# A change to a kernel

A Trainium2 kernel in raw Bass. Each change is traced through the code before it is run; then its result is given, and at the end why.

## The inputs

From the reference program:

~~~python
kernel_name = 'mk_conv_attn_hybrid_d2_conv_nhwc256_r2_33e697'
~~~

The reference program's inputs, by name, type and shape:

~~~text
x: float32 [4, 32, 32, 128]
L0_conv_W_up: float32 [512, 128]
L0_conv_conv_w: float32 [256, 1, 4]
L0_conv_conv_b: float32 [256]
L0_conv_Wq: float32 [64, 4, 4]
L0_conv_Wk: float32 [64, 4, 4]
L0_conv_Wv: float32 [64, 4, 4]
L0_conv_W_i: float32 [8, 768]
L0_conv_b_i: float32 [8]
L0_conv_W_f: float32 [8, 768]
L0_conv_b_f: float32 [8]
L0_conv_norm_w: float32 [256]
L0_conv_skip: float32 [256]
L0_conv_W_down: float32 [128, 256]
L1_attn_fc_w: float32 [128, 128]
L1_attn_fc_b: float32 [128]
L1_attn_score_w: float32 [128]
L1_ffn_Wr: float32 [128, 8]
L1_ffn_br: float32 [8]
L1_ffn_ln_g: float32 [8, 128]
L1_ffn_ln_b: float32 [8, 128]
L1_ffn_W1: float32 [8, 128, 512]
L1_ffn_b1: float32 [8, 512]
L1_ffn_W2: float32 [8, 512, 128]
L1_ffn_b2: float32 [8, 128]
~~~

## The kernel

This version passes the check below. Parts that the changes do not touch are left out, as marked.

~~~python
from contextlib import ExitStack
import concourse.bass as bass
from concourse import mybir
ALU = mybir.AluOpType
ACT = mybir.ActivationFunctionType
AX = mybir.AxisListType
F32 = mybir.dt.float32
BF16 = mybir.dt.bfloat16
I32 = mybir.dt.int32
U32 = mybir.dt.uint32
P = 128
B = 4
C = 128
S = 1024
T = S // P
N = B * P
TOK = B * S
INNER = 256
HALVES = INNER // P
NH = 8
DH = INNER // NH
HPH = NH // HALVES
DE = DH + 1
BH = B * NH
# ... lines 25 to 43 left out
def bc(ap, axis, n):
    shape = list(ap.shape)
    shape.insert(axis, n)
    return ap.unsqueeze(axis).broadcast_to(shape)
class Ring:
# ... lines 49 to 51 left out
    ORDER = ([(n, "next") for n in NEXT_X]
             + [(n, "late") for n in ("y0", "y1", "down0", "down1", "hnT", "fc", "score")]
             + [("z0", "now"), ("z1", "now")] + [(n, "next") for n in NEXT_K]
             + [("tT", "late"), ("logit", "late")] + [(n, "next") for n in NEXT_U] + [("count", "late")])
# ... lines 56 to 61 stand in the diff
        self.base["end"] = self.base["last"] + len(self.names["last"])
        assert prologue % 2 == 0 and len(self.names["first"]) % 2 == 0 and self.per % 2 == 0
    def pick(self, *stages):
        return [n for n, stage in self.ORDER if stage in stages]
    def use(self, t, name):
        kind = {0: "first", T - 1: "last", T: "end"}.get(t, "middle") if isinstance(t, int) else "middle"
        n = self.base[kind] + self.names[kind].index(name)
        return n % 2, (n // 2 + (t - 1) * (self.per // 2) if kind == "middle" else n // 2)
def block_kernel(nc, a, out):
    ctx = ExitStack()
    with ctx:
# ... lines 73 to 77 left out
        def sem(name):
            if name not in sems:
                sems[name] = ctx.enter_context(nc.semaphore(name))
            return sems[name]
        xs = nc.dram_tensor("expert_rows", [E * REGION + ROWS, XW], F32).ap()
        y2 = nc.dram_tensor("expert_out", [2 * TOK, C], F32).ap()
# ... lines 84 to 90 left out
        before = sb("before", [P, P], BF16)
        ones_b = sb("ones_b", [P, P], BF16)
        headmask = sb("headmask", [P, HPH, DE])
        pick = sb("pick", [96, NH, B], BF16)
        neghead = sb("neghead", [96, NH], BF16)
# ... lines 96 to 103 left out
        hsum = sb("hsum", [96, NH], BF16)
# ... lines 105 to 111 left out
        wgT = sb("wgT", [P, 6, 2 * NH])
        kg = sb("kg", [P, HALVES, P + 2 * NH])
        mg = sb("mg", [P, HALVES, 2 * NH])
# ... lines 115 to 129 left out
        x_tok = sb("x_tok", [P, B, T, C])
        xT = sb("xT", [C, B, S])
# ... lines 132 to 142 left out
        qT = sb("qT", [P, HALVES, B, P])
        qpT = sb("qpT", [P, HALVES, B, P])
        kT = sb("kT", [P, HALVES, B, P])
        ktok = sb("ktok", [P, B, INNER])
        vext = sb("vext", [P, B, NH, DE])
        vs = sb("vs", [P, B, NH, DE])
        gates = sb("gates", [P, 2, B, NH])
# ... lines 150 to 163 left out
        gtok = sb("gtok", [P, 2, B, NH])
# ... lines 165 to 167 left out
        KV = sb("KV", [P, HALVES * B, HPH * DE])
        KVm = sb("KVm", [P, HALVES * B, HPH * DE])
# ... lines 170 to 176 left out
        hn = sb("hn", [P, B, NH, DH])
# ... lines 178 to 229 left out
        def over(buf, lo, *shape):
            flat = buf[:] if len(buf.shape) == 2 else buf[:].rearrange(
                {3: "p a b -> p (a b)", 4: "p a b c -> p (a b c)", 5: "p a b c d -> p (a b c d)"}[len(buf.shape)])
            n = 1
            for d in shape[1:]:
                n *= d
            v = flat[0:shape[0], lo:lo + n]
            if len(shape) == 3:
                return v.rearrange("p (a b) -> p a b", a=shape[1])
            if len(shape) == 4:
                return v.rearrange("p (a b c) -> p a b c", a=shape[1], b=shape[2])
            return v
        wup_n = over(hn, 0, P, 4, C)
        wdn_n = over(hn, 4 * C, C, INNER)
        fcw_n = over(hn, 4 * C + INNER, C, C)
        bdT = over(dd, 0, P, 3, HALVES, P)
        wg_n = over(dsq, 0, 2 * NH, 3 * INNER)
        lngb_n = over(dsq, 3 * INNER, 2 * E, C)
        b1n = over(xrow, 0, E, F)
        bparts = over(xrow.bitcast(BF16), 2 * F, E, 3, C)
        past = over(qT, 0, 1, MOE_TILES, E)
        ina = over(kT, 0, 1, MOE_TILES, E)
        rowt = over(cacc, 0, 1, MOE_TILES, E)
        xin = [over(vs, 0, P, 4, SUBS, XW), over(vext, 0, P, 4, SUBS, XW)]
        hidT = [over(sz, 0, P, FK, ROWS), over(sx, 0, P, FK, ROWS)]
        yout = over(yT, 0, P, OUTS, SUBS, C)
# ... lines 256 to 263 stand in the diff
        pO = [pb(f"pO{i}", [P, 512]) for i in range(2)]
        PRO = ([f"x{i}" for i in range(8)] + ["wup", "wdn", "fcw", "bd0", "bd1", "gate", "lnT"]
               + ["gmean", "gvar", "geffx", "geffm"] + ["b1"]
               + Ring.NEXT_X + Ring.NEXT_K + Ring.NEXT_U)
        ring = Ring(len(PRO))
        def use(t, name):
            if t is None:
                n = PRO.index(name)
                return n % 2, n // 2
            return ring.use(t, name)
        def claim(eng, t, name):
            bank, n = use(t, name)
            if not (isinstance(n, int) and n == 0):
                eng.wait_ge(sem(f"general{bank}_read"), n)
            return pG[bank], sem(f"general{bank}_written")
        def arrived(eng, t, name):
            bank, n = use(t, name)
            eng.wait_ge(sem(f"general{bank}_written"), n + 1)
            return pG[bank], sem(f"general{bank}_read")
# ... lines 283 to 285 left out
        def wait_apart(eng, semaphore, value):
            eng.wait_ge(semaphore, value)
            if not isinstance(value, int):
# ... lines 289 to 298 left out
        def _(sp):
            for b in range(B):
                for h in range(2):
                    sp.dma_start(x_tok[:, b, 4 * h:4 * h + 4, :],
                                 x_d[b, 512 * h:512 * h + 512, :].rearrange("(t p) c -> p t c", p=P)
                                 ).then_inc(sem(f"x_loaded{b}{h}"), 16)
            with nc.allow_non_contiguous_dma(reason="small weights, once"):
# ... lines 306 to 318 left out
                ] + [(bif[NH * b:NH * b + NH, k:k + 1], g(("L0_conv_b_i", "L0_conv_b_f")[k], "(h a) -> h a", a=1))
                     for b in range(B) for k in range(2)]:
                    sp.dma_start(dst, src).then_inc(sem("vectors_loaded"), 16)
            sp.dma_start(w1[:, :, :], a["L1_ffn_W1"].rearrange("e d f -> d e f")).then_inc(sem("w1_loaded"), 16)
            for e in range(E):
                sp.dma_start(w2[:, e, :, :], a["L1_ffn_W2"][e].rearrange("(k p) d -> p k d", p=P)
                             ).then_inc(sem("w2_loaded"), 16)
            sp.wait_ge(sem("bparts_made"), 1)
            for k in range(3):
                sp.dma_start(b2p[k:k + 1, :, :], bparts[:, k:k + 1, :]).then_inc(sem("b2p_made"), 16)
            sp.wait_ge(sem("tails_known"), 1)
            sp.wait_ge(sem("pool_tables_made"), 1)
            for e in range(E):
                row = sp.value_load(tailrow[0:1, e:e + 1], min_val=0, max_val=E * REGION - ROWS)
                sp.dma_start(xs[bass.ds(row, ROWS), :].rearrange("(j p) c -> p j c", p=P), bc(tail[:, :], 1, SUBS)
                             ).then_inc(sem("tails_written"), 16)
            sp.dma_start(xs[E * REGION:E * REGION + ROWS, :].rearrange("(j p) c -> p j c", p=P),
                         bc(tail[:, :], 1, SUBS)).then_inc(sem("tails_written"), 16)
            sp.wait_ge(sem("tails_written"), 16 * (E + 1))
            for k in range(2):
                for b in range(B):
                    sp.wait_ge(sem(f"scattered{k}{b}"), 16 * T)
            sp.wait_ge(sem("table_made"), 1)
            def load(i, u):
                row = sp.value_load(firstrow[0:1, bass.ds(i, 1)], min_val=0, max_val=E * REGION)
                sp.dma_start(xin[u // 4][:, u % 4], xs[bass.ds(row, ROWS), :].rearrange("(j p) c -> p j c", p=P)
# ... lines 345 to 347 left out
            with sp.Fori(1, ROUNDS) as r:
                for u in range(UNROLL):
                    sp.wait_ge(sem(f"y_sent{u}"), 16 * SUBS * r)
                    load(r * UNROLL + u, u)
# ... lines 352 to 361 stand in the diff
                for dst, src in [
                    (wup_n[:, :, :], g("L0_conv_W_up", "(o p) c -> p o c", p=P)),
                    (wdn_n[:, :], g("L0_conv_W_down")),
                    (fcw_n[:, :], g("L1_attn_fc_w")),
# ... lines 366 to 368 left out
                    (wg_n[0:NH, :], g("L0_conv_W_i")),
                    (wg_n[NH:2 * NH, :], g("L0_conv_W_f")),
                ]:
                    act.dma_start(dst, src).then_inc(sem("matrices_loaded"), 16)
            for i in range(8):
                bank, read = arrived(act, None, f"x{i}")
                nc.scalar.activation(xT[:, i // 2, 512 * (i % 2):512 * (i % 2) + 512], bank[:, :],
                                     ACT.Copy).then_inc(read, 1)
            bank, read = arrived(act, None, "wup")
            nc.scalar.activation(wupT[:, :, :].rearrange("p o c -> p (o c)"), bank[:, :], ACT.Copy).then_inc(read, 1)
            bank, read = arrived(act, None, "wdn")
            nc.scalar.activation(wdnT[:, :, :].rearrange("p o c -> p (o c)"), bank[:, 0:256],
                                 ACT.Copy).then_inc(read, 1)
            bank, read = arrived(act, None, "fcw")
# ... lines 383 to 392 left out
            def xm_copy(t, src):
                for f in range(HALVES):
                    bank, read = arrived(act, src, f"xm{f}")
# ... lines 396 to 398 left out
            def qkv(t, src):
                for b in range(B):
                    bank, read = arrived(act, src, f"k{b}")
                    if b == 0 and not (isinstance(t, int) and t == 0):
                        act.wait_ge(sem("state_summed"), t)
                    nc.scalar.activation(ktok[:, b, :].rearrange("p (f c) -> p f c", f=2),
# ... lines 405 to 409 left out
                    bank, read = arrived(act, src, f"v{b}")
                    nc.scalar.activation(vext[:, b, :, 0:DH], bank[:, 0:INNER].rearrange("p (h d) -> p h d", h=NH),
                                         ACT.Copy).then_inc(read, 1)
            def qkv2(t, src):
                bank, read = arrived(act, src, "gateT")
# ... lines 415 to 424 left out
                for n, (name, dst) in enumerate([("q0", qT[:, 0]), ("q1", qT[:, 1]), ("kT0", kT[:, 0]), ("kT1", kT[:, 1])]):
                    bank, read = arrived(act, src, name)
                    nc.scalar.activation(dst.rearrange("p b i -> p (b i)"), bank[:, :], ACT.Copy,
                                         scale=DH ** -0.5 if n < 2 else 1.0).then_inc(read, 1)
            def qkv3(t, src):
# ... lines 430 to 437 left out
                bank, read = arrived(act, src, "gtok")
                if not (isinstance(t, int) and t == 0):
                    act.wait_ge(sem("norm_taken"), 2 * t)
                nc.scalar.activation(gtok[:, 0].rearrange("p b h -> p (b h)"), bank[:, 0:BH],
                                     ACT.Copy).then_inc(sem("gscale_ready"), 1)
                nc.scalar.activation(gtok[:, 1].rearrange("p b h -> p (b h)"), bank[:, BH:2 * BH],
                                     ACT.Copy).then_inc(read, 1)
            def exps(t, h):
                act.wait_ge(sem("exponents_ready"), NH * t + h + 1)
                if not (isinstance(t, int) and t == 0 and h < 2):
                    act.wait_ge(sem("weighted"), NH * t + h - 1)
                nc.scalar.activation(D[:, h % 2].rearrange("p b i -> p (b i)"), pA[h % 2][:, :], ACT.Exp
                                     ).then_inc(sem("decay_ready"), 1)
            def out_copy(t, f):
                act.wait_ge(sem("half_ready"), 2 * t + f + 1)
                if not (isinstance(t, int) and t == 0):
# ... lines 454 to 457 left out
            def attn1(t, s):
                bank, read = arrived(act, t, "hnT")
                nc.scalar.activation(hnmT[:, :, :].rearrange("p b i -> p (b i)"), bank[:, :], ACT.Copy
                                     ).then_inc(read, 1)
            def attn1b(t, s):
                bank, read = arrived(act, t, "fc")
# ... lines 464 to 468 left out
            def attn3(t, s):
                bank, read = arrived(act, t, "tT")
                nc.scalar.activation(xtT[:, :, :].rearrange("p b i -> p (b i)"), bank[:, :], ACT.Copy
                                     ).then_inc(read, 1)
            def attn4(t, s):
                act.wait_ge(sem("pex_ready"), s + 1)
                nc.scalar.activation(pex[:, :, :], pex[:, :, :], ACT.Exp).then_inc(sem("pex_exp"), 1)
# ... lines 476 to 481 left out
            def silu_z(t):
                for f in range(HALVES):
                    bank, read = arrived(act, t, f"z{f}")
                    nc.scalar.activation(sz[:, f].rearrange("p b i -> p (b i)"), bank[:, :], ACT.Silu
                                         ).then_inc(read, 1)
            def step(t):
                first, last = (isinstance(t, int) and t == 0), (isinstance(t, int) and t == T - 1)
# ... lines 489 to 497 left out
                if not first:
                    attn1(t, t - 1)
                exps(t, 6)
                if not first:
# ... lines 502 to 507 left out
                if not first:
# ... lines 509 to 513 left out
                if not first:
# ... lines 515 to 542 left out
            for t in range(T):
                act.wait_ge(sem("sum_done"), t + 1)
                act.dma_start(out_d[:, t * P:(t + 1) * P, :].rearrange("b p c -> p b c"),
                              x_tok[:, :, t, :]).then_inc(sem("stored"), 16)
            act.wait_ge(sem("stored"), 16 * T)
        @block.tensor
        def _(pe):
# ... lines 550 to 562 left out
            bank, written = claim(pe, None, "wdn")
# ... lines 564 to 566 left out
            bank, written = claim(pe, None, "fcw")
            tr(bank[:, 0:C], fcw_n[:, :], ident[:, :]).then_inc(written, 1)
            pe.wait_ge(sem("bdT_made"), 6)
            for f in range(HALVES):
                bank, written = claim(pe, None, f"bd{f}")
# ... lines 572 to 574 left out
            bank, written = claim(pe, None, "gate")
# ... lines 576 to 578 left out
            bank, written = claim(pe, None, "lnT")
            pe.wait_ge(sem("vectors_loaded"), 16 * 20)
            tr(bank[:, 0:2 * E], lngb_n[:, :], ident[0:16, 0:16]).then_inc(written, 1)
            bank, written = claim(pe, None, "gmean")
            pe.wait_ge(sem("gstats_done"), B)
            mm(bank[:, 0:B], avg4[:, :], gmv[:, :, 0], start=True, stop=True).then_inc(written, 1)
            bank, written = claim(pe, None, "gvar")
            pe.wait_ge(sem("gvar_in"), 1)
            mm(bank[:, 0:B], avg4[:, :], gv[:, :], start=True, stop=True).then_inc(written, 1)
            bank, written = claim(pe, None, "geffx")
            taken(pe, None, "gate")
# ... lines 590 to 593 left out
            bank, written = claim(pe, None, "geffm")
# ... lines 595 to 597 left out
            bank, written = claim(pe, None, "b1")
# ... lines 599 to 601 left out
            def up(t, src, lo, names):
                for f in range(HALVES):
                    bank, written = claim(pe, src, names[f])
                    if isinstance(t, int):
                        rhs = xT[:, :, P * t:P * t + P]
                    else:
                        rhs = xT[:, :, bass.ds(t * P, P)]
                    mm(bank[:, :], wupT[:, lo + f, :], rhs, start=True, stop=True).then_inc(written, 1)
            def qkv(t, src):
# ... lines 611 to 613 left out
                for b in range(B):
                    bank, written = claim(pe, src, f"k{b}")
# ... lines 616 to 622 left out
                    bank, written = claim(pe, src, f"v{b}")
# ... lines 624 to 626 left out
            def qkv2(t, src):
                bank, written = claim(pe, src, "gateT")
# ... lines 629 to 631 left out
                for w, names in ((0, ("q0", "q1")), (1, ("kT0", "kT1"))):
                    for f in range(HALVES):
                        bank, written = claim(pe, src, names[f])
                        mm(bank[:, :], bd[:, w, f, :], xact[:, f].rearrange("p b i -> p (b i)"),
                           start=True, stop=True).then_inc(written, 1)
            def qkv3(t, src):
                for f in range(HALVES):
                    bank, written = claim(pe, src, f"uq{f}")
# ... lines 640 to 643 left out
                bank, written = claim(pe, src, "gtok")
# ... lines 645 to 648 left out
            def head(t, h):
                f, q = h // HPH, DH * (h % HPH)
                if not (isinstance(t, int) and t == 0 and h < 2):
                    pe.wait_ge(sem("decay_ready"), NH * t + h - 1)
                A = pA[h % 2]
                mm(A[:, :], parts[:, 0, :], bc(pick[:, h, :], 2, P), start=True, stop=False)
# ... lines 655 to 657 left out
                if not (isinstance(t, int) and t == 0 and h < 2):
                    pe.wait_ge(sem("weighted"), NH * t + h - 1)
                for b in range(B):
                    last = mm(pS[h % 2][:, P * b:P * b + P], kT[q:q + DH, f, b, :], qT[q:q + DH, f, b, :],
                              start=True, stop=True)
                last.then_inc(sem("scores_ready"), 1)
            def from_state(t, f):
                if not (isinstance(t, int) and t == 0 and f == 0):
                    pe.wait_ge(sem("half_copied"), 4 * t + 2 * f)
                for b in range(B):
                    mm(pO[b // 2][:, (b % 2) * HPH * DE:(b % 2 + 1) * HPH * DE], qpT[:, f, b, :],
                       KVm[:, f * B + b, :], start=(b % 2 == 0), stop=False, skip_group_check=True)
            def values(t, h):
                pe.wait_ge(sem("weighted"), NH * t + h + 1)
# ... lines 672 to 677 left out
            def state(t):
                pe.wait_ge(sem("vs_ready"), t + 1)
                for b in range(B):
                    bank = (pA + pS)[b]
                    for f in range(HALVES):
                        last = mm(bank[:, f * HPH * DE:(f + 1) * HPH * DE], ktok[:, b, P * f:P * f + P],
                                  vs[:, b, HPH * f:HPH * f + HPH, :].rearrange("p h d -> p (h d)"),
                                  start=True, stop=True)
                last.then_inc(sem("state_summed"), 1)
            def attn1(t, s):
                bank, written = claim(pe, t, "hnT")
                pe.wait_ge(sem("h1_ready"), B * s + B)
                for b in range(B):
                    last = tr(bank[:, P * b:P * b + P], hnm[:, b, :], ident[:, :])
                last.then_inc(written, 1)
            def attn1b(t, s):
                bank, written = claim(pe, t, "fc")
# ... lines 695 to 697 left out
            def attn2(t, s):
                bank, written = claim(pe, t, "score")
                taken(pe, t, "fc")
# ... lines 701 to 703 left out
            def attn3(t, s):
                bank, written = claim(pe, t, "tT")
# ... lines 706 to 708 left out
                last.then_inc(written, 1)
            def attn3b(t, s):
                bank, written = claim(pe, t, "logit")
                taken(pe, t, "tT")
# ... lines 713 to 720 stand in the diff
                for b in range(B):
                    for b2 in range(b + 1, B):
                        mm(bank[:, E * b2:E * b2 + E], ones_b[:, :], selb[:, b, :], start=False, stop=False,
                           skip_group_check=True)
                    last = mm(bank[:, B * E:B * E + E], ones_b[:, :], selb[:, b, :], start=False, stop=(b == B - 1),
                              skip_group_check=True)
                last.then_inc(written, 1)
            def turn_heads(t, s):
                for f in range(HALVES):
                    bank, written = claim(pe, t, f"y{f}")
                    pe.wait_ge(sem("hn_ready"), 2 * s + f + 1)
                    for b in range(B):
                        last = tr(bank[:, P * b:P * b + P],
                                  hn[:, b, HPH * f:HPH * f + HPH, :].rearrange("p h d -> p (h d)"), ident[:, :])
                    last.then_inc(written, 1)
            def down(t, s):
                for k in range(2):
                    bank, written = claim(pe, t, f"down{k}")
# ... lines 739 to 751 left out
            def begin(t):
                pe.wait_ge(sem("parts_ready"), t + 1)
                if not (isinstance(t, int) and t == 0):
                    pe.wait_ge(sem("state_taken"), HALVES * B * t)
                head(t, 0)
            def step(t):
                first, last = (isinstance(t, int) and t == 0), (isinstance(t, int) and t == T - 1)
                if first:
# ... lines 760 to 764 left out
                pe.wait_ge(sem("state_ready"), t + 1)
# ... lines 766 to 769 left out
                if not first:
# ... lines 771 to 773 left out
                if not first:
# ... lines 775 to 780 left out
                if not first:
                    attn1(t, t - 1)
                head(t, 6)
                values(t, 5)
                if not first:
                    attn1b(t, t - 1)
                head(t, 7)
                values(t, 6)
                if not first:
# ... lines 790 to 798 stand in the diff
                    attn3(t, t - 1)
                    attn3b(t, t - 1)
                if not last:
# ... lines 802 to 814 stand in the diff
            attn4(T, T - 1)
            def turn_in(r, u):
                pe.wait_ge(sem(f"rows_loaded{u}"), 16 * (r + 1))
                if not (isinstance(r, int) and r == 0 and u < 2):
# ... lines 819 to 822 left out
            def hidden(r, u):
                i = UNROLL * r + u
                pe.wait_ge(sem("inputs_ready"), i + 1)
                if not (isinstance(r, int) and r == 0 and u < 2):
# ... lines 827 to 833 left out
            def result(r, u):
                i = UNROLL * r + u
                pe.wait_ge(sem("gelu_done"), i + 1)
                if not (isinstance(r, int) and r == 0 and u < 2):
# ... lines 838 to 845 left out
            def round_(r, more):
                for u in range(UNROLL):
# ... lines 848 to 854 left out
                    elif not (isinstance(r, int) and r == 0):
# ... lines 856 to 864 left out
        def _(dve):
# ... lines 866 to 874 left out
            chain(v.memset(KV[:, :, :], 0.0))
            chain(v.memset(mhalf[:, :], -0.5))
            chain(v.memset(eones[:, :], 1.0))
            v.memset(KVm[:, :, :], 0.0).then_inc(sem("state_ready"), 1)
            for i in range(8):
                bank, n = use(None, f"x{i}")
                dve.wait_ge(sem(f"general{bank}_read"), n + 1)
                v.bn_stats(gst[:, i // 2, i % 2, :], xT[:, i // 2, 512 * (i % 2):512 * (i % 2) + 512]
# ... lines 883 to 888 left out
            for w in range(3):
                for f in range(HALVES):
                    v.tensor_tensor(bdT[:, w, f, :].rearrange("p (n d) -> p n d", d=4),
                                    block4[:, :].rearrange("p (n d) -> p n d", d=4),
                                    bc(wqkv_n[:, w, f, :], 1, 32), ALU.mult).then_inc(sem("bdT_made"), 1)
            for f in range(HALVES):
                bank, read = arrived(dve, None, f"bd{f}")
                v.tensor_copy(bd[:, :, f, :], bank[:, 0:3 * P].rearrange("p (w c) -> p w c", w=3)).then_inc(read, 1)
            bank, read = arrived(dve, None, "gate")
            v.tensor_copy(wgT[:, :, :].rearrange("p j g -> p (j g)"), bank[:, 0:96]).then_inc(read, 1)
            bank, read = arrived(dve, None, "lnT")
            v.tensor_copy(lngbT[:, :], bank[:, 0:2 * E]).then_inc(read, 1)
            bank, read = arrived(dve, None, "gmean")
# ... lines 902 to 906 left out
            bank, read = arrived(dve, None, "gvar")
            v.tensor_scalar(gr[:, :], bank[:, 0:B], GN_EPS, None, ALU.add).then_inc(read, 1)
            dve.wait_ge(sem("gr_done"), 1)
            for b in range(B):
                v.tensor_scalar(xT[:, b, :], xT[:, b, :], gm[:, b:b + 1], gr[:, b:b + 1], ALU.subtract, ALU.mult
                                ).then_inc(sem("xn_ready"), 1)
            bank, read = arrived(dve, None, "geffx")
            chain(v.tensor_copy(kg[:, 0, P:P + 16], bank[:, 0:16]))
            v.tensor_copy(kg[:, 1, 0:16], bank[:, 16:32]).then_inc(read, 1)
            bank, read = arrived(dve, None, "geffm")
# ... lines 917 to 922 left out
            bank, read = arrived(dve, None, "b1")
# ... lines 924 to 930 left out
            def halo(t, f):
                if isinstance(t, int) and t == 0:
# ... lines 933 to 945 left out
            def gate(t, src):
                taken(dve, src, "gateT")
                if isinstance(t, int) and t == 0:
                    v.memset(rcar[:, 0:1], NEG).then_inc(sem("gate_chain"), 1)
                else:
                    v.tensor_copy(rcar[:, 0:1], gc[:, 1, P - 1:P]).then_inc(sem("gate_chain"), 1)
                v.tensor_scalar(fmin[:, :], gpre[:, 1, :], 0.0, None, ALU.min
                                ).then_inc(sem("gate_chain"), 1)
                dve.wait_ge(sem("fln_done"), t + 1)
                dve.wait_ge(sem("gate_chain"), 10 * t + 2)
                v.tensor_tensor_scan(lc[:, :], fmin[:, :], fabs[:, :], lcar[:, 0:1], ALU.add, ALU.subtract
                                     ).then_inc(sem("gate_chain"), 1)
                dve.wait_ge(sem("gate_chain"), 10 * t + 3)
                v.tensor_copy(lcar[:, :], lc[:, P - 1:P]).then_inc(sem("gate_chain"), 1)
                v.tensor_tensor(gc[:, 0, :], gpre[:, 0, :], lc[:, :], ALU.subtract).then_inc(sem("g_done"), 1)
                dve.wait_ge(sem("g_done"), t + 1)
                dve.wait_ge(sem("gate_chain"), 10 * t + 4)
                v.tensor_tensor_scan(gc[:, 1, :], gc[:, 0, :], gc[:, 0, :], rcar[:, 0:1], ALU.max, ALU.max
                                     ).then_inc(sem("c_ready"), 1)
                dve.wait_ge(sem("c_ready"), t + 1)
                v.tensor_scalar(rcar[:, 1:2], gc[:, 1, P - 1:P], -1.0, None, ALU.mult).then_inc(sem("r_end_ready"), 1)
                v.tensor_tensor(fmin[:, :], lc[:, :], gc[:, 1, :], ALU.add).then_inc(sem("m_ready"), 1)
                v.tensor_copy(parts[0:BH], gc[:, :, :]).then_inc(sem("gate_chain"), 1)
                dve.wait_ge(sem("gate_chain"), 10 * t + 5)
                v.tensor_tensor(r1[:, :, :], gc[:, :, :], parts[0:BH], ALU.subtract).then_inc(sem("gate_chain"), 1)
                dve.wait_ge(sem("gate_chain"), 10 * t + 6)
                v.tensor_copy(parts[BH:2 * BH], r1[:, :, :]).then_inc(sem("gate_chain"), 1)
                v.tensor_copy(gmid[:, :, :], r1[:, :, :]).then_inc(sem("gate_chain"), 1)
                dve.wait_ge(sem("gate_chain"), 10 * t + 8)
                v.tensor_tensor(r2[:, :, :], r1[:, :, :], gmid[:, :, :], ALU.subtract).then_inc(sem("gate_chain"), 1)
                dve.wait_ge(sem("gate_chain"), 10 * t + 9)
                v.tensor_copy(parts[2 * BH:3 * BH], r2[:, :, :]).then_inc(sem("gate_chain"), 1)
                dve.wait_ge(sem("gate_chain"), 10 * t + 10)
                v.tensor_tensor(cexp[:, :, :], bc(parts[:, 1, :], 1, B), bc(ofbatch[:, :], 2, P), ALU.mult
                                ).then_inc(sem("parts_ready"), 1)
            def qprime(t, src):
                for f in range(HALVES):
                    bank, read = arrived(dve, src, f"uq{f}")
                    taken(dve, src, f"q{f}")
                    v.tensor_tensor(qpT[:, f].rearrange("p b i -> p (b i)"), qT[:, f].rearrange("p b i -> p (b i)"),
                                    bank[:, :], ALU.mult).then_inc(sem("qp_ready"), 1)
                    v.tensor_copy(decay[:, f, :], bank[:, :].rearrange("p (b i) -> p b i", b=B)[:, :, P - 1]
                                  ).then_inc(read, 1)
            def weigh(t, h):
                dve.wait_ge(sem("decay_ready"), NH * t + h + 1)
                dve.wait_ge(sem("scores_ready"), NH * t + h + 1)
                v.tensor_tensor(PT[:, h % 2].rearrange("p b i -> p (b i)"), pS[h % 2][:, :],
                                D[:, h % 2].rearrange("p b i -> p (b i)"), ALU.mult).then_inc(sem("weighted"), 1)
            def new_state(t):
                dve.wait_ge(sem("state_summed"), t + 1)
                for b in range(B):
                    for f in range(HALVES):
                        v.scalar_tensor_tensor(KV[:, f * B + b, :], KV[:, f * B + b, :], decay[:, f, b:b + 1],
                                               (pA + pS)[b][:, f * HPH * DE:(f + 1) * HPH * DE],
                                               ALU.mult, ALU.add).then_inc(sem("state_taken"), 1)
            def norm_a(t, f):
# ... lines 1002 to 1015 left out
                v.tensor_tensor(dd[:, f].rearrange("p b h d -> p (b h) d"), num.rearrange("p b h d -> p (b h) d"),
                                bc(mu[:, f].rearrange("p b h -> p (b h)"), 2, DH), ALU.subtract
                                ).then_inc(sem("norm_read"), 1)
            def norm_b(t, f):
                dve.wait_ge(sem("dsq_done"), 2 * t + f + 1)
                v.tensor_reduce(var[:, f], dsq[:, f], AX.X, ALU.add).then_inc(sem("norm_chain"), 1)
                dve.wait_ge(sem("norm_chain"), 8 * (2 * t + f) + 6)
                v.tensor_tensor(var[:, f], var[:, f], rr[:, f], ALU.mult).then_inc(sem("norm_chain"), 1)
                dve.wait_ge(sem("norm_chain"), 8 * (2 * t + f) + 7)
                v.tensor_tensor(var[:, f], var[:, f], rr[:, f], ALU.mult).then_inc(sem("norm_chain"), 1)
                dve.wait_ge(sem("norm_chain"), 8 * (2 * t + f) + 8)
                v.tensor_scalar(var[:, f], var[:, f], 1.0 / DH, LN_EPS, ALU.mult, ALU.add).then_inc(sem("var_c"), 1)
            def norm2(t, f):
# ... lines 1029 to 1031 left out
                v.tensor_tensor(hn[:, :, HPH * f:HPH * f + HPH, :], dd[:, f], bc(rr[:, f], 3, DH), ALU.mult
                                ).then_inc(sem("hn_ready"), 1)
            def gated(t, s, f):
                bank, read = arrived(dve, t, f"y{f}")
# ... lines 1036 to 1041 left out
            def row(t, b):
                if isinstance(t, int):
                    return x_tok[:, b, t, :]
                return x_tok[:, b, bass.ds(t, 1), :].rearrange("p a c -> p (a c)")
            def xtok(t, k):
                if isinstance(t, int):
                    return x_tok[:, 2 * k:2 * k + 2, t, :]
                return x_tok[:, 2 * k:2 * k + 2, bass.ds(t, 1), :].rearrange("p b a c -> p b (a c)")
            def residual(t, s):
                for k in range(2):
                    bank, read = arrived(dve, t, f"down{k}")
                    v.tensor_tensor(x1[:, 2 * k:2 * k + 2, :], xtok(s, k), bank[:, 0:2 * C].rearrange(
                        "p (b c) -> p b c", b=2), ALU.add).then_inc(read, 1)
                taken(dve, t, "down0")
                taken(dve, t, "down1")
                for b in range(B):
                    v.bn_stats(st1[:, b, :], x1[:, b, :]).then_inc(sem("residual_chain"), 1)
                for b in range(B):
                    wait_apart(dve, sem("residual_chain"), 2 * B * s + b + 1)
                    v.bn_aggr(mv1[:, b, :], st1[:, b, :]).then_inc(sem("residual_chain"), 1)
                dve.wait_ge(sem("residual_chain"), 2 * B * s + 2 * B)
                v.tensor_scalar(rs1[:, :], mv1[:, :, 1], LN_EPS, None, ALU.add).then_inc(sem("var1_ready"), 1)
            def attn1(t, s):
                dve.wait_ge(sem("rs1_ready"), s + 1)
                for b in range(B):
                    v.tensor_scalar(hnm[:, b, :], x1[:, b, :], mv1[:, b, 0:1], rs1[:, b:b + 1], ALU.subtract,
                                    ALU.mult).then_inc(sem("h1_ready"), 1)
            def attn2(t, s):
                bank, read = arrived(dve, t, "score")
# ... lines 1071 to 1075 left out
                v.tensor_tensor(wat[:, :, :], bc(esc[:, :], 1, B), bc(emax[:, :], 2, B), ALU.subtract
# ... lines 1077 to 1079 left out
            def attn3(t, s):
# ... lines 1081 to 1087 left out
                v.tensor_tensor(wat[:, :, :], wat[:, :, :], bc(wsum[:, :], 2, B), ALU.mult).then_inc(sem("softmax_chain"), 1)
# ... lines 1089 to 1104 left out
            def attn4(t, s):
                dve.wait_ge(sem("rs3_ready"), s + 1)
                for b in range(B):
                    v.tensor_scalar(xt[:, b, :], row(s, b), mv3[:, b, 0:1], rs3[:, b:b + 1], ALU.subtract,
                                    ALU.mult).then_inc(sem("xt_ready"), 1)
                v.tensor_tensor(v2[:, :], rs3[:, :], rs3[:, :], ALU.mult).then_inc(sem("variance_chain"), 1)
                dve.wait_ge(sem("variance_chain"), 2 * s + 1)
                v.tensor_tensor(v2[:, :], v2[:, :], mv3[:, :, 1], ALU.mult).then_inc(sem("variance_chain"), 1)
                dve.wait_ge(sem("variance_chain"), 2 * s + 2)
                v.tensor_scalar(v2[:, :], v2[:, :], LN_EPS, None, ALU.add).then_inc(sem("v2_ready"), 1)
            def attn5(t, s):
                bank, read = arrived(dve, t, "logit")
                v.tensor_tensor(lg[:, :, :], bank[:, 0:B * E].rearrange("p (b e) -> p b e", b=B), bc(brb[:, :], 1, B),
                                ALU.add).then_inc(read, 1)
                taken(dve, t, "logit")
                v.tensor_reduce(lmax[:, :], lg[:, :, :], AX.X, ALU.max).then_inc(sem("rank_chain"), 1)
                other = bc(lg[:, :, :], 2, E)
                own = bc(lg[:, :, :], 3, E)
                v.tensor_tensor(cmp[:, :, :, :], other, own, ALU.is_gt).then_inc(sem("rank_chain"), 1)
                v.tensor_tensor(ceq[:, :, :, :], other, own, ALU.is_equal).then_inc(sem("rank_chain"), 1)
                dve.wait_ge(sem("rank_chain"), 6 * s + 1)
                v.tensor_tensor(pex[:, :, :], lg[:, :, :], bc(lmax[:, :], 2, E), ALU.subtract
                                ).then_inc(sem("pex_ready"), 1)
                dve.wait_ge(sem("rank_chain"), 6 * s + 3)
                v.tensor_tensor(ceq[:, :, :, :].rearrange("p b e f -> p b (e f)"),
                                ceq[:, :, :, :].rearrange("p b e f -> p b (e f)"),
                                bc(lower8[:, :, :].rearrange("p e f -> p (e f)"), 1, B), ALU.mult
                                ).then_inc(sem("rank_chain"), 1)
                dve.wait_ge(sem("rank_chain"), 6 * s + 4)
                v.tensor_tensor(cmp[:, :, :, :], cmp[:, :, :, :], ceq[:, :, :, :], ALU.add).then_inc(sem("rank_chain"), 1)
                dve.wait_ge(sem("rank_chain"), 6 * s + 5)
                v.tensor_reduce(rank[:, :, :], cmp[:, :, :, :], AX.X, ALU.add).then_inc(sem("rank_chain"), 1)
                dve.wait_ge(sem("rank_chain"), 6 * s + 6)
# ... lines 1138 to 1145 stand in the diff
                v.tensor_tensor(offs[:, :], offs[:, :], bank[:, B * E:B * E + E], ALU.add).then_inc(read, 1)
                dve.wait_ge(sem("pex_exp"), s + 1)
                dve.wait_ge(sem("oh_done"), 2 * s + 2)
                v.tensor_tensor(tmpk[:, :, :, :].rearrange("p k b e -> p k (b e)"),
                                oh[:, :, :, :].rearrange("p k b e -> p k (b e)"),
                                bc(pex[:, :, :].rearrange("p b e -> p (b e)"), 1, 2), ALU.mult
# ... lines 1152 to 1158 left out
                if not (isinstance(s, int) and s == 0):
# ... lines 1160 to 1163 left out
                v.tensor_tensor(xrow[:, :, :, C].rearrange("p b k -> p k b"), wk[:, :, :], bc(wks[:, :], 1, 2),
# ... lines 1165 to 1169 left out
                for b in range(B):
                    v.tensor_scalar(xrow[:, b, :, 0:C], bc(xt[:, b, :], 1, 2), rs4[:, b:b + 1], None, ALU.mult
                                    ).then_inc(sem("row_part"), 1)
                v.tensor_tensor(tmpk[:, :, :, :].rearrange("p k b e -> p k (b e)"),
                                oh[:, :, :, :].rearrange("p k b e -> p k (b e)"),
                                bc(pos[:, :, :].rearrange("p b e -> p (b e)"), 1, 2), ALU.mult
# ... lines 1176 to 1186 left out
            gate(0, None)
            qprime(0, None)
            dve.wait_ge(sem("b2p_made"), 48)
            chain(v.tensor_copy(offs[:, :], region0[:, :]))
            def step(t):
                first, last = (isinstance(t, int) and t == 0), (isinstance(t, int) and t == T - 1)
                weigh(t, 0)
                if not first:
                    norm2(t - 1, 0)
                    norm2(t - 1, 1)
                weigh(t, 1)
                weigh(t, 2)
                if not first:
# ... lines 1200 to 1244 stand in the diff
            attn5(T, T - 1)
            attn6(T, T - 1)
            taken(dve, T, "count")
            chain(v.tensor_copy(tailrow[:, :], offs[0:1, :]))
# ... lines 1249 to 1255 left out
            tile_i = bc(til[:, :], 2, E)
            chain(v.tensor_tensor(past[:, :, :], bc(tend[:, :], 1, MOE_TILES), tile_i, ALU.is_le))
# ... lines 1258 to 1260 left out
            chain(v.tensor_tensor(ina[:, :, :], bc(tbeg[:, :], 1, MOE_TILES), tile_i, ALU.is_le))
            chain(v.tensor_tensor(ina[:, :, :], ina[:, :, :], past[:, :, :], ALU.subtract))
            chain(v.tensor_tensor(rowt[:, :, :], tile_i, bc(tbeg[:, :], 1, MOE_TILES), ALU.subtract))
            chain(v.tensor_scalar(rowt[:, :, :], rowt[:, :, :], float(ROWS), None, ALU.mult))
            chain(v.tensor_tensor(rowt[:, :, :], rowt[:, :, :], bc(region0[0:1, :], 1, MOE_TILES), ALU.add))
# ... lines 1266 to 1282 left out
            def y_out(r, u):
                i = UNROLL * r + u
                dve.wait_ge(sem("result_ready"), i + 1)
                if not (isinstance(r, int) and r == 0 and u < OUTS):
# ... lines 1287 to 1291 left out
            def round_(r, more):
                packed = dve.value_load(ahead[0:1, bass.ds(r, 1)], min_val=0, max_val=E ** UNROLL - 1)
                for u in range(UNROLL):
# ... lines 1295 to 1301 left out
                    elif not (isinstance(r, int) and r == 0):
# ... lines 1303 to 1305 left out
            chain(v.tensor_tensor(digits[:, :, :], shifted, bc(power[:, :], 1, ROUNDS), ALU.mult))
# ... lines 1307 to 1313 left out
            round_(0, True)
            with dve.Fori(1, ROUNDS - 1) as r:
                round_(r, True)
# ... lines 1317 to 1327 stand in the diff
            g = nc.gpsimd
            made = [0]
            def chain(ins):
                made[0] += 1
# ... lines 1332 to 1348 left out
            chain(g.memset(headmask[:, :, :], 1.0))
            hm = headmask[:, :, :]
# ... lines 1351 to 1353 left out
            for k in range(3):
                chain(select(pick[BH * k:BH * k + BH, :, :], [[1, NH], [NH, B]], ALU.not_equal, 1.0, 0, -1))
            chain(g.memset(spread[:, :, :, :, :], 0.0))
            for f in range(HALVES):
                chain(select(spread[:, f], [[NH, B], [1, HPH], [0, DH]], ALU.not_equal, 1.0, HPH * f, -1))
# ... lines 1359 to 1363 left out
            for h in range(2, NH):
# ... lines 1365 to 1383 left out
            def values_scaled(t):
                w = gtok[:, 0].rearrange("p b h -> p (b h)")
                g.tensor_tensor(vs[:, :, :, :].rearrange("p b h d -> p (b h) d"),
                                vext[:, :, :, :].rearrange("p b h d -> p (b h) d"), bc(w, 2, DE), ALU.mult
                                ).then_inc(sem("vs_ready"), 1)
# ... lines 1389 to 1392 left out
            def rsqrt(ap, n, ready, count, done):
                pool.wait_ge(sem(ready), count)
                g.tensor_tensor(ap, ap, mhalf[:, 0:n], ALU.pow).then_inc(sem(done), 1)
            def scatter(s):
                wait_apart(pool, sem("slots_ready"), s + 1)
                wait_apart(pool, sem("row_part"), (2 + B) * (s + 1))
                for k in range(2):
                    for b in range(B):
                        g.indirect_dma_start(
                            xs, bass.IndirectOffsetOnAxis(slot[:, k, b:b + 1].bitcast(U32), 0), xrow[:, b, k, :], None
                        ).then_inc(sem(f"scattered{k}{b}"), 16)
            def late(s):
                rsqrt(rs3[:, :], B, "var3_ready", s + 1, "rs3_ready")
            def late2(s):
                pool.wait_ge(sem("v2_ready"), s + 1)
                g.tensor_tensor(rs4[:, :], v2[:, :], mhalf[:, 0:B], ALU.pow).then_inc(sem("rs4_ready"), 1)
            def head_rstd(t, f):
                rsqrt(var[:, f].rearrange("p b h -> p (b h)"), B * HPH, "var_c", 2 * t + f + 1, "rstd_ready")
# ... lines 1411 to 1419 stand in the diff
                for f in range(HALVES):
                    g.tensor_scalar(sx[:, f], xact[:, f], vecs[:, 2, f:f + 1], 0.0, ALU.mult, ALU.add
                                    ).then_inc(sem("sx_ready" if f else "sx_half"), 1)
                if not first:
# ... lines 1424 to 1442 stand in the diff
            def send(r, u):
                wait_apart(pool, sem("y_weighted"), UNROLL * r + u + 1)
                for j in range(SUBS):
                    g.indirect_dma_start(
                        y2, bass.IndirectOffsetOnAxis(xin[u // 4][:, u % 4, j, C + 1:C + 2].bitcast(U32), 0),
# ... lines 1448 to 1473 left out
~~~

## The check

Each version is built for the chip and then run in the instruction-level simulator with its race detector on. The run must end, and the outputs must be finite and agree with the reference within bounds. A version can fail by a data race, a semaphore race, a deadlock, NaN or inf, wrong values, a read of memory that it has not written, or a refusal by the build. The simulator fills memory that was never written with NaN and refuses most reads of bytes that still belong to an earlier tile.

## Change 1, to the kernel above

~~~diff
--- before.py
+++ after.py
@@ -56,6 +56,8 @@
     def __init__(self, prologue):
         self.names = {"first": self.pick("now", "next"), "middle": self.pick("now", "next", "late"),
                       "last": self.pick("now", "late"), "end": self.pick("late")}
+        self.names["last"].remove("count")
+        self.names["end"].insert(self.names["end"].index("fc") + 1, "count_before")
         self.per = len(self.names["middle"])
         self.base = {"first": prologue, "middle": prologue + len(self.names["first"])}
         self.base["last"] = self.base["middle"] + (T - 2) * self.per
@@ -256,8 +258,9 @@
         xeT = over(osb, 0, C, WBUFS, ROWS)
         w1f = [over(buf, F * i, C, F) for buf in (D, xact) for i in range(2)]
         w2f = [over(buf, F * i, P, FK * C) for buf in (PT, qpT) for i in range(2)]
-        ya = over(xT, 0, P, 4, 2 * B * C)
-        ya = ya.rearrange("p i (g c) -> p i g c", c=C)
+        ya = [over(xT, 2 * B * C * i, P, 2 * B * C) for i in range(4)]
+        ya += [over(buf, 0, P, 2 * B * C) for buf in (kT, qT, hn, ktok)]
+        ya = [buf.rearrange("p (g c) -> p g c", c=C) for buf in ya]
         pG = [pb(f"pG{i}", [P, 512]) for i in range(2)]
         pA = [pb(f"pA{i}", [P, 512]) for i in range(2)]
         pS = [pb(f"pS{i}", [P, 512]) for i in range(2)]
@@ -352,10 +355,8 @@
             for u in range(UNROLL):
                 sp.wait_ge(sem(f"y_sent{u}"), 16 * SUBS * ROUNDS)
             for t in range(T):
-                if t >= 4:
-                    sp.wait_ge(sem("sum_done"), t - 3)
-                sp.dma_start(ya[:, t % 4], y2.rearrange("(kb t p) c -> t p kb c", kb=2 * B, p=P)[t]
-                             ).then_inc(sem(f"y_loaded{t % 4}"), 16)
+                sp.dma_start(ya[t], y2.rearrange("(kb t p) c -> t p kb c", kb=2 * B, p=P)[t]
+                             ).then_inc(sem(f"y_loaded{t}"), 16)
         @block.scalar
         def _(act):
             with nc.allow_non_contiguous_dma(reason="small weights, once"):
@@ -713,8 +714,8 @@
                 for b in range(B):
                     last = mm(bank[:, E * b:E * b + E], xtT[:, b, :], wr[:, :], start=True, stop=True)
                 last.then_inc(written, 1)
-            def attn4(t, s):
-                bank, written = claim(pe, t, "count")
+            def attn4(t, s, name="count"):
+                bank, written = claim(pe, t, name)
                 pe.wait_ge(sem("sel_ready"), s + 1)
                 mm(bank[:, 0:B * E], before[:, :], selb[:, :, :].rearrange("p b e -> p (b e)"), start=True,
                    stop=False, skip_group_check=True)
@@ -790,9 +791,9 @@
                     attn2(t, t - 1)
                 up(t, t, 2, ("z0", "z1"))
                 values(t, 7)
-                pe.wait_ge(sem("decay_ready"), NH * t + NH)
-                state(t)
                 if not last:
+                    pe.wait_ge(sem("decay_ready"), NH * t + NH)
+                    state(t)
                     qkv(t + 1, t)
                     qkv2(t + 1, t)
                 if not first:
@@ -802,13 +803,14 @@
                     qkv3(t + 1, t)
                 if not last:
                     begin(t + 1)
-                if not first:
+                if not first and not last:
                     attn4(t, t - 1)
             between(pe, step)
             turn_heads(T, T - 1)
             down(T, T - 1)
             attn1(T, T - 1)
             attn1b(T, T - 1)
+            attn4(T, T - 2, "count_before")
             attn2(T, T - 1)
             attn3(T, T - 1)
             attn3b(T, T - 1)
@@ -1138,8 +1140,8 @@
                 for k in range(2):
                     v.tensor_scalar(oh[:, k], rank[:, :, :], float(k), None, ALU.is_equal).then_inc(sem("oh_done"), 1)
                 v.tensor_scalar(selb[:, :, :], rank[:, :, :], 1.5, None, ALU.is_lt).then_inc(sem("sel_ready"), 1)
-            def attn6(t, s):
-                bank, read = arrived(dve, t, "count")
+            def attn6(t, s, name="count"):
+                bank, read = arrived(dve, t, name)
                 v.tensor_tensor(pos[:, :, :], bank[:, 0:B * E].rearrange("p (b e) -> p b e", b=B),
                                 bc(offs[:, :], 1, B), ALU.add).then_inc(sem("route_chain"), 1)
                 dve.wait_ge(sem("route_chain"), 7 * s + 1)
@@ -1200,45 +1202,51 @@
                     gated(t, t - 1, 0)
                     gated(t, t - 1, 1)
                 weigh(t, 3)
-                if not first:
-                    residual(t, t - 1)
-                weigh(t, 4)
                 if not last:
                     conv(t + 1, t, [0])
                     halo(t + 2, 0)
+                if not first:
+                    residual(t, t - 1)
+                weigh(t, 4)
                 weigh(t, 5)
+                if not first:
+                    attn1(t, t - 1)
                 if not last:
                     conv(t + 1, t, [1])
                     halo(t + 2, 1)
-                if not first:
-                    attn1(t, t - 1)
                 weigh(t, 6)
                 norm_a(t, 0)
                 weigh(t, 7)
                 if not first:
                     attn2(t, t - 1)
                 norm_b(t, 0)
-                new_state(t)
+                if not last:
+                    new_state(t)
                 norm_a(t, 1)
                 if not first:
                     attn3(t, t - 1)
+                if last:
+                    norm_b(t, 1)
                     attn4(t, t - 1)
-                if not last:
-                    gate(t + 1, t)
+                    return
+                if not first:
+                    attn4(t, t - 1)
+                gate(t + 1, t)
                 if not first:
                     attn5(t, t - 1)
-                if not last:
-                    qprime(t + 1, t)
+                qprime(t + 1, t)
                 norm_b(t, 1)
                 if not first:
                     attn6(t, t - 1)
             between(dve, step)
             for f in range(HALVES):
                 norm2(T - 1, f)
+            attn5(T - 1, T - 2)
             for f in range(HALVES):
                 gated(T, T - 1, f)
             residual(T, T - 1)
             attn1(T, T - 1)
+            attn6(T, T - 2, "count_before")
             attn2(T, T - 1)
             attn3(T, T - 1)
             attn4(T, T - 1)
@@ -1317,11 +1325,11 @@
             round_(ROUNDS - 1, False)
             y_out(ROUNDS - 1, UNROLL - 1)
             for t in range(T):
-                dve.wait_ge(sem(f"y_loaded{t % 4}"), 16 * (t // 4 + 1))
-                v.tensor_tensor(x_tok[:, :, t, :], x_tok[:, :, t, :], ya[:, t % 4, 0:B], ALU.add
+                dve.wait_ge(sem(f"y_loaded{t}"), 16)
+                v.tensor_tensor(x_tok[:, :, t, :], x_tok[:, :, t, :], ya[t][:, 0:B], ALU.add
                                 ).then_inc(sem("sum_a"), 1)
                 dve.wait_ge(sem("sum_a"), t + 1)
-                v.tensor_tensor(x_tok[:, :, t, :], x_tok[:, :, t, :], ya[:, t % 4, B:2 * B], ALU.add
+                v.tensor_tensor(x_tok[:, :, t, :], x_tok[:, :, t, :], ya[t][:, B:2 * B], ALU.add
                                 ).then_inc(sem("sum_done"), 1)
         @block.gpsimd
         def _(pool):
@@ -1411,9 +1419,10 @@
             def row_rstd(s):
                 rsqrt(rs1[:, :], B, "var1_ready", s + 1, "rs1_ready")
             def step(t):
-                first = isinstance(t, int) and t == 0
-                pool.wait_ge(sem("gscale_ready"), t + 1)
-                values_scaled(t)
+                first, last = (isinstance(t, int) and t == 0), (isinstance(t, int) and t == T - 1)
+                if not last:
+                    pool.wait_ge(sem("gscale_ready"), t + 1)
+                    values_scaled(t)
                 wait_apart(pool, sem("xact_ready"), 2 * t + 2)
                 if not first:
                     wait_apart(pool, sem("y_ready"), 2 * t)
@@ -1424,19 +1433,26 @@
                     row_rstd(t - 1)
                 square(t, 0)
                 head_rstd(t, 0)
-                pool.wait_ge(sem("state_taken"), B * HALVES * (t + 1))
-                g.tensor_tensor(KVm[:, :, :], KV[:, :, :],
-                                bc(headmask[:, :, :].rearrange("p h d -> p (h d)"), 1, HALVES * B),
-                                ALU.mult).then_inc(sem("state_ready"), 1)
+                if not last:
+                    pool.wait_ge(sem("state_taken"), B * HALVES * (t + 1))
+                    g.tensor_tensor(KVm[:, :, :], KV[:, :, :],
+                                    bc(headmask[:, :, :].rearrange("p h d -> p (h d)"), 1, HALVES * B),
+                                    ALU.mult).then_inc(sem("state_ready"), 1)
                 square(t, 1)
                 if not first:
                     late(t - 1)
+                if last:
+                    head_rstd(t, 1)
+                    late2(t - 1)
+                    return
+                if not first:
                     late2(t - 1)
                 head_rstd(t, 1)
                 if not first:
                     scatter(t - 1)
             between(pool, step)
             row_rstd(T - 1)
+            scatter(T - 2)
             late(T - 1)
             late2(T - 1)
             scatter(T - 1)
~~~

### Trace

1. Hunks in order.
   - Ring: `"count"` leaves `last`; `"count_before"` enters `end` after `fc`.
   - `ya` becomes eight buffers: four in `xT`, then `kT`, `qT`, `hn`, `ktok`.
   - SP: eight loads on `y_loaded0..7`, with no `sum_done` wait.
   - PE `attn4` takes a name. In the last step `state` and its `decay_ready` wait go, and `attn4` goes too. After the steps, `attn4(T, T-2, "count_before")` is added.
   - DVE `attn6` takes a name. `conv`/`halo` half 0 move before `residual`, and `attn1` moves before half 1. The last step drops `new_state`, puts `norm_b(t, 1)` before `attn4`, and returns. `attn5` and `attn6` for T-2 move to the tail.
   - DVE final sum: uses `ya[t]` and `y_loaded{t}`.
   - Pool: the last step drops `values_scaled` and the KVm product, runs `head_rstd(t, 1)` before `late2`, and leaves `scatter(T-2)` to the tail.

2. Ring arithmetic, T = 8. `last` is y0, y1, down0, down1, hnT, fc, score, z0, z1, tT, logit: 11 names. `base["last"]` is even, by the assertion on prologue, first and per, so `logit` is on bank 0. `base["end"]` is now odd. `end` is y0(1), y1(0), down0(1), down1(0), hnT(1), fc(0), count_before(1), score(0), tT(1), logit(0), count(1). Both kinds use the integer branch of `use`, `n % 2, n // 2`, so an odd base is handled. The claims in PE's tail are y0, y1, down0, down1, hnT, fc, count_before, score, tT, logit, count, exactly that order.

3. Can a claim in the tail wait on a read that comes later? y0 on bank 1 needs `tT` of the last step, read by ACT. y1 on bank 0 needs `logit` of the last step, read by `attn5(T - 1, T - 2)`. That call stands before `gated(T, ...)` on DVE, so y1 is not waited for first. tT of the tail needs count_before read: `attn6(T, T-2, "count_before")` stands before DVE's `attn2` and `attn3`. Its own inputs include `oh`, `pex_exp` and `rs4`, all from T-2. No cycle there.

4. `attn4` at count_before waits `sel_ready >= T-1`. `attn5(T-1, T-2)` supplies the (T-1)th increment. The Tth comes from `attn5(T, T-1)`, after `attn6(T, T-2)` has received count_before, so selb is not overwritten while PE reads it. `route_chain` 7*s, `rank_chain` 6*s and `row_part` (2+B)*(s+1) still see s = 6 and then 7.

5. ACT's `attn4` waits `pex_ready >= s+1` and its step is not changed. Does ACT now stall before something that DVE needs ahead of the moved `attn5`? In between stand `norm_b(t, 1)`, DVE `attn4` and the two `norm2`. `norm_b` needs `dsq_done`, and the Pool step runs `square(t, 1)`. `attn4` needs `rs3_ready` from Pool `late`. `norm2`'s waits are left out, but its known new input is the rstd from Pool. ACT's half copy and tT copy were already needed before `attn5` in the old order (`norm_a(t, 1)`, then logit). No printed line makes ACT owe anything after pex. After that ACT reaches pex_exp, then hnT.

6. Pool in the last step: square 0, head_rstd 0, square 1, `late`, head_rstd 1, `late2`. DVE: norm_b 0, norm_a 1, attn3 (var3), norm_b 1 (var_c), attn4 (waits rs3, gives v2). Each Pool wait is met by an earlier or concurrent DVE item, and `rs3_ready` precedes head_rstd 1. The `norm_chain` order a0, b0, a1, b1 is kept.

7. Pool tail: `row_rstd(T-1)` needs `residual(T, T-1)`, then `scatter(T-2)` needs slots from `attn6(T, T-2)`. DVE `attn1(T)` before that needs rs1, already produced. Then `late(T-1)` needs attn3, later on DVE. `attn6(T, T-1)` reuses xrow after scatter(T-2), which is issued earlier. The order closes.

8. Buffers that live longer: `xt`, `rs4`, `pex`, `selb`, `oh` of T-2. `residual(T)` writes x1, st1, mv1, rs1; `attn1(T)` writes hnm. `attn6(T, T-2)` reads xt and rs4, and `attn4(T, T-1)` writes xt and v2 after it. `late2(T-1)` comes after both. No overlap among the printed names.
   `offs`: the first `attn6` increments `read` of bank 1. PE's tT claim waits for it, and PE's later logit write reaches DVE before the next `attn6`, so the two accesses are ordered.

9. Dropped state work. `begin(t)` runs for t at most T-1 and needs `state_taken` 8*(T-1), from steps 0..T-2. `state_ready` T is the memset plus T-1 products. ACT's `state_summed` wait is at most T-1. `exps` and `weigh` of the last step need no state. The `decay_ready` wait guarded pA against `state`, which is gone. MoE writes to the banks follow `rows_loaded`, behind `table_made`, behind DVE's `weigh`.

10. Moved DVE work in a middle step. `conv(t+1, t, [0])` needs the copied xm. In the ring NEXT_X precedes y0, so those banks must be read before y0 and y1 can both be claimed, and `gated` already precedes `conv`. ACT's copies therefore do not depend on `residual`. The body of `conv` is left out; Pool's sx needs `y_ready` 2t, given by `gated`, and stands before `row_rstd`. `attn1` needs only `rs1_ready`, and Pool needs nothing from conv half 1. Moving it earlier releases PE and ACT sooner.

11. `ya` sizes: 2*B*C = 1024 elements. `kT` and `qT` 2*4*128 = 1024, `hn` 4*8*32 = 1024, `ktok` 4*256 = 1024, `xT` 4096 for four. All are 128 partitions and exact, and `over` handles three and four dims. Each is [P, 8, C], matching `p kb c`; `ya[t][:, 0:B]` is [P, 4, C].
    Other tenants: `ina` in kT, `past` in qT, used by DVE before its rounds. SP writes `ya` only after `y_sent{u}` reaches 16*SUBS*ROUNDS, which follows every DVE round. `hn`'s last PE read comes before y1 arrives. `ktok` of T-1 is written by ACT and no longer read by `state`; that copy precedes ACT reads PE waited on, and ScalarE is strict FIFO by the Trainium skill's PSUM page.

12. Loads: one DMA per semaphore, awaited at 16, which is the full count that the Trainium skill's DMA page requires. Eight buffers need no reuse wait. Four more semaphores; the total cannot be formed from the printed lines.

13. Forecast: pass. The riskiest new access is the T-2 routing carried past the last step, where bank 0 must be freed for y1. `attn5(T - 1, T - 2)` before `gated(T, T - 1, f)` closes it, and `attn6` before `attn2` frees bank 1 for tT. What remains are the left-out bodies of `conv`, `norm2` and ACT's step.

Verdict before the run: it passes the check (chance of passing: 85 in 100).

### Result

The version passed the check.

## Why change 1 passed

A near version deadlocked:

~~~text
DeadlockException: Deadlock detected!
simulate(): machine quiescent with 12 timeline(s) still parked — deadlock:
  Core 0: DVE waits for PE, PE waits for DVE.
  The program has branches, so an instruction said to be still to come may never run.
  Core 0: DVE is stuck at I-3541 (EventSemaphore, just before kernel.py:1040): general0_written (Sem150) is 125 and must be >= 126. PE I-2090 (Matmult, kernel.py:734) would add 1, but comes 4 instructions after I-2086, where PE is stuck; 4 more instructions would add to it.
[cut]
~~~

From that version to this one:

~~~diff
--- before.py
+++ after.py
@@ -1242,9 +1242,9 @@
             for f in range(HALVES):
                 norm2(T - 1, f)
+            attn5(T - 1, T - 2)
             for f in range(HALVES):
                 gated(T, T - 1, f)
             residual(T, T - 1)
             attn1(T, T - 1)
-            attn5(T, T - 2)
             attn6(T, T - 2, "count_before")
             attn2(T, T - 1)
~~~

The last step now leaves routing of block T-2 unfinished. With 11 names in `last` and an even base, its `logit` lies on bank 0. The base of `end` is odd, so y0 takes bank 1 and y1 bank 0. The code's rule: `claim` waits until every earlier use of that bank has been read. PE therefore cannot write y1 until DVE has read the last step's `logit`. DVE does so in `attn5(T - 1, T - 2)`, placed before `gated(T, T - 1, f)`, which waits for y1.

The near version had `attn5(T, T - 2)` after `attn1(T, T - 1)`. Its DVE stood at `general0_written` 125, needing 126. PE's I-2090 would have supplied that increment, but PE was parked at I-2086. The message does not print PE's semaphore; it is likely `general0_read`, in y1's claim. That closes the cycle the message names: DVE waits for PE, PE for DVE.

The old call also named the wrong use: with T it would await the tail's `logit`, written only after later tail work. The deadlock came before that call, so this is not run. The moved call corrects both place and index. Afterwards `attn6(T, T - 2, "count_before")` reads bank 1 before `attn3` needs tT. Because it waits for count_before, PE's matmuls have read selb before `attn5(T, T - 1)` rewrites it.

On a chip. No chip run of this version is shown, and a pass in the simulator leaves that open.

The trace in hindsight. The forecast was right. Step 3, on the parities of step 2, decided it: y1 on bank 0 needs the last step's `logit` read, and the moved `attn5` supplies that before `gated`. Recounted, 11 names in each list, 1024 elements for each new buffer, 8*(T-1) for `state_taken` and T for `state_ready` all hold. Steps 5 (ACT's step and `norm2`) and 10 (`conv`) rested on left-out bodies. Step 7 gave only issue order for reuse of xrow after `scatter(T-2)`; the guard is likely in left-out lines of `attn6`. The result settles these doubts for the simulator only.

To carry over. When work is carried from a last loop step into a tail that shares alternating PSUM banks, recompute each tail claim's bank and find the read it awaits. That read must precede, on its engine, any wait for the new claim's data, and must name the use of the step that wrote it.
